# A change to a kernel

A Trainium2 kernel in raw Bass. Each change is traced through the code before it is run; then its result is given, and at the end why.

## The inputs

The reference program's inputs, by name, type and shape:

~~~text
L0_attn_x: float32 [4, 1024, 128]
L0_attn_time_decay: float32 [1, 1, 128]
L0_attn_time_first: float32 [1, 1, 128]
L0_attn_time_mix_k: float32 [1, 1, 128]
L0_attn_time_mix_v: float32 [1, 1, 128]
L0_attn_time_mix_r: float32 [1, 1, 128]
L0_attn_Wk: float32 [128, 128]
L0_attn_Wv: float32 [128, 128]
L0_attn_Wr: float32 [128, 128]
L0_attn_Wo: float32 [128, 128]
L0_ffn_w_gate: int32 [384, 128]
L0_ffn_w_up: int32 [384, 128]
L0_ffn_w_down: int32 [128, 384]
L1_attn_Wq: float32 [128, 128]
L1_attn_bq: float32 [128]
L1_attn_Wk: float32 [128, 128]
L1_attn_bk: float32 [128]
L1_attn_Wv: float32 [128, 128]
L1_attn_bv: float32 [128]
L1_attn_Wo: float32 [128, 128]
L1_attn_bo: float32 [128]
L1_ffn_ln_gamma: float32 [128]
L1_ffn_ln_beta: float32 [128]
L1_ffn_abel_w: float32 [128, 128]
L1_ffn_abel_b: float32 [128]
L1_ffn_moe_gate_w: float32 [128, 8]
L1_ffn_moe_gate_b: float32 [8]
L1_ffn_ew1: float32 [8, 128, 256]
L1_ffn_eb1: float32 [8, 256]
L1_ffn_ew2: float32 [8, 256, 128]
L1_ffn_eb2: float32 [8, 128]
L1_ffn_gens: float32 [3, 128, 128]
L1_ffn_gc_w: float32 [256, 1]
L1_ffn_gc_b: float32 [1]
~~~

## The kernel

This version passes the check below. Parts that the changes do not touch are left out, as marked.

~~~python
from contextlib import ExitStack
import concourse.bass as bass
from concourse import mybir
ALU = mybir.AluOpType
ACT = mybir.ActivationFunctionType
F32 = mybir.dt.float32
F16 = mybir.dt.float16
BF16 = mybir.dt.bfloat16
I32 = mybir.dt.int32
U32 = mybir.dt.uint32
AX = mybir.AxisListType
RMAX = bass.bass_isa.ReduceOp.max
P = 128
TILES = 4
# ... lines 15 to 17 left out
QSCALE = 1.0 / 127.0
WS = 64.0
# ... lines 20 to 27 left out
    before = [v for v in range(u) if MM1_BANK[v] == MM1_BANK[u]]
# ... lines 29 to 31 left out
def after(eng, sem, count):
    if isinstance(count, int) and count <= 0:
        return
    eng.wait_ge(sem, count)
# ... lines 36 to 40 left out
    def __init__(self, eng, sem, per_chunk=0):
        self.eng, self.sem, self.per_chunk = eng, sem, per_chunk
# ... lines 43 to 45 left out
    def link(self, instruction, wait=None):
# ... lines 47 to 87 left out
    def take(self, dims, dt=F32, parts=P):
        n = 1
        for d in dims:
            n *= d
        words = n if dt not in (F16, BF16) else n // 2
        view = self.whole[0:parts, self.used:self.used + words]
        self.used += words
        assert self.used <= self.whole.shape[1], self.used
        if dt != F32:
            view = view.bitcast(dt)
        if len(dims) == 2:
            view = view.rearrange("p (a b) -> p a b", a=dims[0])
        if len(dims) == 3:
            view = view.rearrange("p (a b c) -> p a b c", a=dims[0], b=dims[1])
        return view
def macaron_kernel(nc, ins, out):
    B, T, C = ins["L0_attn_x"].shape
    TOK = B * T
    NCH = TOK // CH
    NT = TOK // P
    HB = ins["L0_ffn_w_gate"].shape[0] // P
    E, _, EH = ins["L1_ffn_ew1"].shape
    EB = EH // P
    NU = E * EB
# ... lines 112 to 114 left out
    with ctx:
# ... lines 116 to 118 left out
        def sem(name):
            return ctx.enter_context(nc.semaphore(name))
        psum = ctx.enter_context(nc.psum_tensor("bank", [P, 8 * CH], F32))
        bank = [psum[:, i * CH:(i + 1) * CH] for i in range(8)]
        X = sb("X", [P, NT * P])
        ident = sb("ident", [P, P])
# ... lines 125 to 144 left out
        ew2hi = sb("ew2hi", [P, NU, P], F16)
        ew2lo = sb("ew2lo", [P, NU, P], F16)
        abhi = sb("abhi", [P, P], F16)
        ablo = sb("ablo", [P, P], F16)
        ebw = sb("ebw", [P, P])
# ... lines 150 to 190 left out
        f0.hlo = a.take([2 * HB, CH], F16)
# ... lines 192 to 215 left out
        sm = Buffers()
        sm.wi = a.take([3, HB * P], I32)
        sm.wf = a.take([3, HB * P])
        sm.wa = a.take([4, P])
        sm.ew1 = a.take([NU, P])
        sm.ew2 = a.take([NU, P])
        sm.ab = a.take([P])
        sm.eb2 = a.take([P], parts=E)
        sm.eb2T = a.take([E])
        sm.G = a.take([NROT, P])
        sm.GT = a.take([NROT, P])
        sm.rr = a.take([NROT, 2 * P])
        sm.ident3 = a.take([NROT, P])
        sm.MT = a.take([P])
        sm.R = a.take([P])
        sm.blkT = a.take([NU // TILES, CH])
        sm.bias = a.take([CH], parts=3)
        sm.bias_left = a.take([2, CH], parts=3)
        sm.bias_part = a.take([3, CH], BF16, parts=3)
        sm.bias_row = a.take([3, CH], parts=3)
        a = Arena(arena)
        mo = Buffers()
        mo.xn = a.take([CH])
        mo.xhi = a.take([2, CH], F16)
        mo.xlo = a.take([2, CH], F16)
        mo.wB = a.take([2, E, CH])
        mo.hw = a.take([4, CH])
        mo.hhi = a.take([8, CH], F16)
        mo.hlo = a.take([8, CH], F16)
        mo.ab = a.take([2, CH])
        mo.dm = a.take([CH])
        mo.r = a.take([CH])
        mo.lgs = a.take([TILES, E])
        mo.top = a.take([TILES, E])
        mo.topi = a.take([TILES, E], U32)
        mo.topf = a.take([TILES, E])
        mo.dtop = a.take([TILES])
        mo.th = a.take([TILES])
# ... lines 254 to 260 stand in the diff
        fl.qk = a.take([2, 2 * CH])
        fl.v = a.take([3, CH])
# ... lines 263 to 281 left out
        fl.oT = a.take([CH])
        fl.qqT = a.take([2, CH])
# ... lines 284 to 289 stand in the diff
        S0.w_ffn0 = sem("setup_w_ffn0")
        S0.w_attn0 = sem("setup_w_attn0")
        S0.w_moe = sem("setup_w_moe")
        S0.w_gens = sem("setup_w_gens")
        S0.w_flow = sem("setup_w_flow")
        S0.consts = sem("setup_consts")
        S0.pool = sem("setup_pool")
        S0.loop_pe = sem("setup_loop_pe")
        S0.pair = sem("setup_pair")
        S0.cast = sem("setup_cast")
        S0.trf = sem("setup_trf")
        S0.f0hi = sem("setup_f0hi")
        S0.decay = sem("setup_decay")
        S0.rest = sem("setup_rest")
        S0.e1hi = sem("setup_e1hi")
        S0.folds = sem("setup_folds")
        S0.small = sem("setup_small")
        S0.small2 = sem("setup_small2")
        S0.eb2T = sem("setup_eb2T")
        S0.g = sem("setup_g")
        S0.eye = sem("setup_eye")
        S0.w_ew2 = sem("setup_w_ew2")
        S0.var0 = sem("setup_var0")
        S0.f0lo = sem("setup_f0lo")
        S0.rots = sem("setup_rots")
        S0.gtp = sem("setup_gtp")
        S0.gt = sem("setup_gt")
        S0.rot = sem("setup_rot")
        S0.hp = sem("setup_hp")
        S0.mtp = sem("setup_mtp")
        S0.mt = sem("setup_mt")
        S0.ft = sem("setup_ft")
        S0.fT = sem("setup_fT")
        S0.fm = sem("setup_fm")
        S0.fhi = sem("setup_fhi")
        S0.flo = sem("setup_flo")
        S0.bias = S0.pool
        S0.bias_rows = sem("setup_bias_rows")
        S0.place = sem("setup_place")
# ... lines 329 to 335 left out
        FF = Semaphores()
        FF.z = sem("ffn_z")
        FF.tr = sem("ffn_tr")
        FF.x = sem("ffn_x")
        FF.xhi = sem("ffn_xhi")
        FF.xlo = sem("ffn_xlo")
        FF.gu = sem("ffn_gu")
        FF.sg = sem("ffn_sg")
        FF.h = sem("ffn_h")
        FF.hhi = sem("ffn_hhi")
        FF.hlo = sem("ffn_hlo")
        FF.down_mm = sem("ffn_down_mm")
        FF.y = sem("ffn_y")
        FF.down = sem("ffn_down")
        TM = Semaphores()
        TM.z = sem("mix_z")
        TM.tr = sem("mix_tr")
# ... lines 353 to 371 left out
        MO = Semaphores()
        MO.z = sem("moe_z")
        MO.tr = sem("moe_tr")
        MO.x = sem("moe_x")
        MO.own = sem("moe_own")
        MO.xhi = sem("moe_xhi")
        MO.xlo = sem("moe_xlo")
        MO.xn = sem("moe_xn")
        MO.logits = sem("moe_logits")
        MO.dtop = sem("moe_dtop")
        MO.th = sem("moe_th")
        MO.wpair = sem("moe_wpair")
        MO.wpT = sem("moe_wpT")
        MO.wT = sem("moe_wT")
        MO.abel_mm = sem("moe_abel_mm")
        MO.abel = sem("moe_abel")
# ... lines 388 to 393 stand in the diff
        MO.hlo = sem("moe_hlo")
        MO.mm2 = sem("moe_mm2")
        MO.dm = sem("moe_dm")
        MO.gate = sem("moe_gate")
        MO.tg = sem("moe_tg")
        MO.zadd = sem("moe_zadd")
        MO.m = sem("moe_m")
        MO.r = sem("moe_r")
        MO.rT = sem("moe_rT")
        FL = Semaphores()
        FL.z = sem("flow_z")
        FL.tr = sem("flow_tr")
# ... lines 406 to 448 left out
        FOLD = Buffers()
        FOLD.m, FOLD.turn, FOLD.small, FOLD.out, FOLD.row = 0, (1, 2, 3, 4), 7, (5, 6), 7
        CREDIT = 1
        def wait_apart(eng, sem, count, word=0):
# ... lines 453 to 460 left out
        def stages(eng, ffn0, mixing, experts, flow, ahead, products=False):
# ... lines 462 to 467 left out
            if products:
                eng.wait_ge(FF.down, NCH)
            else:
                eng.wait_ge(FF.x, NCH + CREDIT)
# ... lines 472 to 479 left out
            if products:
                eng.wait_ge(FF.down, 2 * NCH)
            else:
                eng.wait_ge(FF.x, 2 * NCH + CREDIT)
            eng.wait_ge(S0.flo, NU // TILES + 1)
            eng.wait_ge(S0.fhi, NU // TILES + 1)
# ... lines 486 to 502 left out
        wrows = nc.dram_tensor("wrows", [2, E, CH], F32).ap()
# ... lines 504 to 507 left out
        def _(sp):
            sp.dma_start(sm.G, ins["L1_ffn_gens"].rearrange("r p c -> p r c")).then_inc(S0.w_gens, 16)
# ... lines 510 to 512 left out
            sp.dma_start(sm.wi[:, 2, :], ins["L0_ffn_w_down"]).then_inc(S0.w_ffn0, 16)
            sp.dma_start(X3[:, 0:TILES, :], x_tiles[:, 0:TILES, :]).then_inc(S0.x_first, 16)
            for k, name in enumerate(("Wk", "Wv", "Wr", "Wo")):
                sp.dma_start(sm.wa[:, k, :], ins[f"L0_attn_{name}"]).then_inc(S0.w_attn0, 16)
# ... lines 517 to 523 left out
            for half in (slice(0, NU // 2), slice(NU // 2, NU)):
                sp.dma_start(sm.ew2[:, half, :], ew2_rows[:, half, :]).then_inc(S0.w_ew2, 16)
# ... lines 526 to 539 left out
            for dst, src in moe_loads:
                sp.dma_start(dst, src).then_inc(S0.w_moe, 16)
            for k, name in enumerate(("Wq", "Wk", "Wv", "Wo")):
                sp.dma_start(fw[:, k, :], ins[f"L1_attn_{name}"]).then_inc(S0.w_flow, 16)
            for k, name in enumerate(("bq", "bk", "bv", "bo")):
                for r in range(3):
                    sp.dma_start(sm.bias[r:r + 1, k * P:(k + 1) * P],
                                 ins[f"L1_attn_{name}"].rearrange("(o c) -> o c", o=1)).then_inc(S0.w_flow, 16)
            def routes(c):
# ... lines 549 to 560 stand in the diff
            for c in range(NCH):
                routes(c)
# ... lines 563 to 569 left out
            sp.wait_ge(stored, 16 * NCH)
        @block.gpsimd
        def _(pool):
            def setup():
                pool.memset(ident[:, :], 0.0).then_inc(S0.pool, 1)
                pool.memset(sm.ident3, 0.0).then_inc(S0.pool, 1)
                pool.wait_ge(S0.pool, 1)
                pool.affine_select(out=ident[:, :], in_=ident[:, :], compare_op=ALU.not_equal, fill=1.0, base=0,
# ... lines 578 to 584 left out
                pool.memset(ebw[:, :], 0.0).then_inc(S0.consts, 1)
# ... lines 586 to 632 left out
            def rstd_part(S, number, n):
                def link(instruction):
                    norm_chain.link(instruction)
                split = NCH - LATE[number]
                parts = ((0, 1), (1, 2), (2, split), (split, NCH)) if number != 5 else ((0, 1), (1, 2), (2, 4), (4, 8))
                part = lambda whole: chunk_cols(whole[:, :], slice(*parts[n]), number if number in STRIDED else 0)
                h = part(neghalf)
                if S is MO:
                    link(pool.tensor_tensor(part(rr), part(v2), h, ALU.pow))
                    link(pool.tensor_tensor(part(nbias2), part(nmean), part(rr), ALU.mult))
                else:
                    link(pool.tensor_tensor(part(veps), part(var), part(eps), ALU.add))
                    link(pool.tensor_tensor(part(rstd), part(veps), h, ALU.pow))
                    link(pool.tensor_tensor(part(nbias), part(nmean), part(rstd), ALU.mult))
                pool.memset(pool_spare[:, :], 0.0).then_inc(LN.rstd, 1)
            def keep_part(number, chunks):
# ... lines 649 to 652 left out
                link(pool.tensor_tensor(part(rstd), part(veps), part(neghalf), ALU.pow))
                link(pool.tensor_tensor(part(nbias), part(nmean), part(rstd), ALU.mult))
# ... lines 655 to 669 stand in the diff
                        pool.memset(fl.cum1, FLOW_EPS).then_inc(S.init, 1)
                        pool.memset(fl.cum2, FLOW_EPS).then_inc(S.init, 1)
                    rstd_part(S, number, n)
# ... lines 673 to 678 left out
                if number == 3:
                    pool.wait_ge(S0.small2, 1)
# ... lines 681 to 696 stand in the diff
                def step(i, p, far, lead, mid, lag):
                    o = p * CH
                    if mid:
# ... lines 700 to 710 left out
                            pool.wait_ge(S.sr, i + 1)
                            pool.tensor_tensor(tm.ns, tm.num, tm.sr[:, p, :], ALU.mult).then_inc(S.num, 1)
# ... lines 713 to 719 stand in the diff
                deep_pipeline(pool, first, NCH, step)
            def experts(S, first, number):
                def step(i, p, lead, mid, lag):
                    def low(u):
                        pool.wait_ge(S.hhi, NU * i + u + 1)
                        pool.tensor_tensor(mo.hlo[:, u % 8, :], mo.hw[:, u % 4, :], mo.hhi[:, u % 8, :],
                                           ALU.subtract).then_inc(S.hlo, 1)
                    for u in range(NU):
# ... lines 728 to 769 left out
        def _(act):
            A = act.activation
            def setup():
                act.wait_ge(S0.gtp, 1)
                A(sm.GT.rearrange("p a b -> p (a b)"), bank[6][:, 0:NROT * P], ACT.Copy).then_inc(S0.gt, 1)
                for k in range(3):
                    act.wait_ge(S0.trf, k + 1)
                    A(f0hi[:, k, :], bank[k][:, 0:HB * P], ACT.Copy).then_inc(S0.f0hi, 1)
# ... lines 778 to 785 left out
                normalise(0, 0, FF.z, 0, 1)
                for r in range(NROT):
                    act.wait_ge(S0.gtp, r + 2)
                    A(sm.rr[:, r, P:2 * P], bank[5 + r][:, P:2 * P], ACT.Copy).then_inc(S0.gt, 1)
                act.wait_ge(FF.tr, 1)
                A(f0.xhi[:, 0, :], bank[0][:, :], ACT.Copy).then_inc(FF.xhi, 1)
                act.wait_ge(S0.w_moe, 16 * N_MOE)
                act.wait_ge(S0.folds, 1)
                A(ew1hi[:, :, :], sm.ew1, ACT.Identity, scale=gamma_s[:, 0:1]).then_inc(S0.e1hi, 1)
                A(abhi[:, :], sm.ab, ACT.Identity, scale=gamma_s[:, 0:1]).then_inc(S0.e1hi, 1)
            def fold_a():
                act.wait_ge(S0.small, 1)
                A(sm.eb2T, bank[FOLD.m][:, 0:E], ACT.Copy).then_inc(S0.eb2T, 1)
                for g in range(NU // TILES):
                    act.wait_ge(S0.ft, g + 1)
                    A(sm.blkT[:, g, :], bank[FOLD.turn[g]][:, :], ACT.Copy).then_inc(S0.fT, 1)
                    if g == 0:
                        act.wait_ge(S0.mtp, 1)
                        A(sm.MT, bank[FOLD.m][:, 0:P], ACT.Copy).then_inc(S0.mt, 1)
                    if g == 1:
                        act.wait_ge(S0.mtp, 2)
                        A(sm.R, bank[FOLD.m][:, 0:P], ACT.Copy).then_inc(S0.mt, 1)
            def fold_b(blocks):
# ... lines 809 to 817 stand in the diff
                A(ebw[0:E, :], bank[FOLD.small][0:E, P:2 * P], ACT.Copy, scale=WS).then_inc(S0.fhi, 1)
            def normalise(c, zp, sem, first, number, tiles=range(TILES)):
                scale, bias = (rr, nbias2) if number in (4, 6) else (rstd, nbias)
                parts = (1, 2, 3, 4) if number == 5 else (1, 2, 4)
                if tiles[0] == 0 and isinstance(c, int) and c < first + len(parts):
                    act.wait_ge(LN.rstd, 4 * (number - 1) + parts[c - first])
                for t in tiles:
                    tile = tile_of(c - first, t, number)
                    last = A(Z[:, zp, t * P:(t + 1) * P], X[:, bass.ds(tile * P, P)], ACT.Identity,
                             bias=bias[:, bass.ds(tile, 1)], scale=scale[:, bass.ds(tile, 1)])
# ... lines 828 to 832 left out
            def ffn0(S, first, number):
                def step(i, p, lead, mid, lag):
                    def low(j):
                        act.wait_ge(S.h, HB * i + j + 1)
                        A(f0.hhi[:, HB * p + j, :], f0.h[:, (HB * p + j) % 2, :], ACT.Copy).then_inc(S.hhi, 1)
                    for j in range(HB):
                        if lead and mid and j == HB - 1:
                            act.wait_ge(S.tr, i + 2)
                            A(f0.xhi[:, 1 - p, :], bank[0][:, :], ACT.Copy).then_inc(S.xhi, 1)
                        if mid and not lead and j > 1:
                            low(j - 1)
                        if mid:
                            act.wait_ge(S.gu, HB * i + j + 1)
                            A(f0.sg[:, (HB * p + j) % 2, :], bank[1 + (HB * p + j) % 2][:, :], ACT.Silu,
                              scale=QSCALE).then_inc(S.sg, 1)
# ... lines 848 to 851 left out
                        if lag and j == 1:
                            act.wait_ge(S.down_mm, i)
                            A(f0.y, bank[5][:, :], ACT.Copy).then_inc(S.y, 1)
                        if lead and not mid and j == HB - 1:
# ... lines 856 to 862 stand in the diff
                        fold_b((2, 3))
# ... lines 864 to 866 left out
            def mixing(S, first, number):
                def step(i, p, far, lead, mid, lag):
                    n = 1 - p
                    def decays(m):
                        act.wait_ge(S.d, 2 * (i + 1) + m + 1)
                        for k, sign in enumerate((-1.0, 1.0) if m == 0 else (1.0, -1.0)):
                            A(tm.rl[:, 2 * m + k, :], tm.d[:, m, :], ACT.Relu, scale=sign).then_inc(S.rl, 1)
# ... lines 874 to 876 left out
                        A(tm.ex[:, 4 * n + 2 * m:4 * n + 2 * m + 2, :], tm.rl[:, 2 * m:2 * m + 2, :], ACT.Exp,
                          scale=-1.0).then_inc(S.ex, 1)
                    if far and lead:
                        normalise(i + 2, p, S.z, first, number)
                    if lead:
                        act.preload_act_table_set("natural_log_exp_and_others")
                        decays(0)
                    if far:
                        act.wait_ge(S.tr, i + 3)
                        after(act, S.kv, 3 * (i + 2))
                        o = 1 + p * CH
                        A(tm.XN[:, o:o + CH], bank[0][:, :], ACT.Copy).then_inc(S.xn, 1)
                    if lead:
# ... lines 890 to 895 stand in the diff
                        act.wait_ge(S.dex, 2 * i + 1)
                        A(tm.r0, tm.lnd, ACT.Exp, scale=-1.0).then_inc(S.dex, 1)
# ... lines 898 to 903 left out
            def experts(S, first, number):
                def step(i, p, lead, mid, lag, onward):
                    def high(c, u):
                        act.wait_ge(S.hw, NU * c + u + 1)
                        after(act, S.mm2, NU * c + u - 7)
                        A(mo.hhi[:, u % 8, :], mo.hw[:, u % 4, :], ACT.Copy).then_inc(S.hhi, 1)
                    def copies(i):
                        act.wait_ge(S.tr, i + 2)
                        A(mo.xn, bank[6][:, :], ACT.Copy).then_inc(S.xn, 1)
                        A(mo.xhi[:, 1 - p, :], bank[6][:, :], ACT.Copy).then_inc(S.xhi, 1)
                    for u in range(NU):
                        if mid:
                            act.wait_ge(S.mm1, NU * i + u + 1)
                            A(bank[MM1_BANK[u]][:, :], bank[MM1_BANK[u]][:, :], ACT.Gelu, scale=1.0 / WS,
# ... lines 918 to 926 left out
                        if lag and u == 9:
                            act.wait_ge(S.gate, i)
                            A(bank[6][:, :], bank[6][:, :], ACT.Tanh, scale=0.5, bias=gcbh[:, :]).then_inc(S.tg, 1)
                        if lead and u == 6:
                            act.wait_ge(S.dtop, i + 2)
                            A(mo.th, mo.dtop, ACT.Tanh, scale=0.5).then_inc(S.th, 1)
# ... lines 933 to 941 left out
            def flow(S, first, number):
                def turned_output(c):
                    act.wait_ge(S.oTp, c + 1)
                    after(act, S.out, c)
                    A(fl.oT, bank[4], ACT.Copy).then_inc(S.oT, 1)
# ... lines 947 to 953 left out
                def value_copy(a):
# ... lines 955 to 957 left out
                    A(fl.v[:, a % 3, :], bank[0], ACT.Copy).then_inc(S.v, 1)
                for i in range(-1, NCH + 1):
# ... lines 960 to 963 left out
                    if a < NCH:
                        act.wait_ge(S.tr, a + 1)
                        after(act, S.vp, a)
                        A(fl.xT, bank[1], ACT.Copy).then_inc(S.xT, 1)
                    if i == 0:
                        gates(a)
                    if now:
                        act.preload_act_table_set("natural_log_exp_and_others")
                        act.wait_ge(S.pr2, b + 1)
                        A(fl.cum2, psum[:, 3 * CH:5 * CH], ACT.Copy).then_inc(S.snap2, 1)
# ... lines 974 to 984 left out
                    if now:
                        act.wait_ge(S.rc, b + 1)
                        A(fl.cum3, bank[3][:, 0:TILES * HEADS], ACT.Copy).then_inc(S.snap3, 1)
                    if a + 1 < NCH:
                        normalise(a + 1, (a + 1) % 2, S.z, first, number)
                    if a < NCH:
                        act.wait_ge(S.pr, a + 1)
                        A(fl.cum1, psum[:, CH:3 * CH], ACT.Copy).then_inc(S.snap1, 1)
                    if now:
                        act.wait_ge(S.qqTp, b + 1)
                        after(act, S.oTp, b - 1)
                        A(fl.qqT[:, b % 2, :], bank[3], ACT.Copy).then_inc(S.qqT, 1)
# ... lines 997 to 1000 left out
        def _(dve):
            TS, TT, STT = dve.tensor_scalar, dve.tensor_tensor, dve.scalar_tensor_tensor
            flat = "p a b -> p (a b)"
            halves = "p (a b) -> p a b"
            def setup():
# ... lines 1006 to 1015 left out
                def low(k):
                    dve.wait_ge(S0.f0hi, k + 1)
                    TT(f0lo[:, k, :], bank[k][:, 0:HB * P], f0hi[:, k, :], ALU.subtract).then_inc(S0.f0lo, 1)
# ... lines 1019 to 1036 left out
                for i in range(SQUARINGS):
# ... lines 1038 to 1045 left out
                    if i == SQUARINGS - 3:
                        dve.wait_ge(S0.w_moe, 16 * N_MOE)
                        TS(gamma_s[:, :], gamma[:, :], WS, None, ALU.mult).then_inc(S0.folds, 1)
# ... lines 1049 to 1051 left out
                dve.wait_ge(FF.xhi, 1)
                TT(f0.xlo[:, 0, :], bank[0][:, :], f0.xhi[:, 0, :], ALU.subtract).then_inc(FF.xlo, 1)
                variances(1, False)
                variances(1, True)
# ... lines 1056 to 1062 left out
                STT(out=ew1lo[:, :, :], in0=sm.ew1, scalar=gamma_s[:, 0:1], in1=ew1hi[:, :, :], op0=ALU.mult,
                    op1=ALU.subtract)
                STT(out=ablo[:, :], in0=sm.ab, scalar=gamma_s[:, 0:1], in1=abhi[:, :], op0=ALU.mult,
                    op1=ALU.subtract)
# ... lines 1067 to 1069 left out
            def fold_a():
                small = bank[FOLD.row]
                dve.wait_ge(S0.small2, 1)
                dve.tensor_copy(gate_b4[:, :, :], small[:, 0:E].rearrange("p (o e) -> p o e", o=1)
                                .to_broadcast([P, TILES, E]))
# ... lines 1075 to 1080 stand in the diff
                    last = dve.bn_stats(stats[:, bass.ds(tile, 1), :], X[:, bass.ds(tile * P, P)])
                last.then_inc(LN.bn, 1)
            norm_chain = Chain(dve, LN.dve)
            def variances(number, last):
                split = NCH - LATE[number]
                chunks = slice(split, NCH) if last else slice(1 if number == 1 else 0, split)
                dve.wait_ge(LN.bn, NCH * number - 1 - (0 if last else LATE[number]))
                variance_of(chunks, number if number == 6 else 0, LN.var, number in (4, 6))
            def variance_of(chunks, number, sem, twice=False):
# ... lines 1090 to 1093 left out
                TT(m, col(1), col(4), ALU.subtract).then_inc(LN.dve, 1)
                TT(v, col(2), col(5), ALU.add).then_inc(LN.dve, 1)
                norm_chain.n += 2
                link(STT(out=nm, in0=col(1), scalar=-1.0, in1=col(4), op0=ALU.mult, op1=ALU.subtract))
                TS(nm, nm, 0.5, None, ALU.mult).then_inc(LN.dve, 1)
                norm_chain.n += 1
                link(STT(out=m, in0=m, scalar=0.25, in1=m, op0=ALU.mult, op1=ALU.mult))
                last = STT(out=v, in0=v, scalar=1.0 / P, in1=m, op0=ALU.mult, op1=ALU.add)
# ... lines 1102 to 1112 left out
            def add_to_x(c, first, in0, scalar, sem, number=0):
# ... lines 1114 to 1117 left out
                STT(out=xc, in0=in0, scalar=scalar, in1=xc, op0=ALU.mult, op1=ALU.add).then_inc(sem, 1)
# ... lines 1119 to 1128 left out
            def ffn0(S, first, number):
                if first == 0:
                    dve.memset(spare[:, 1:2], 0.0).then_inc(S.x, CREDIT)
                def step(i, p, lead, mid, lag):
                    if mid:
                        for j in range(HB):
                            if lead and j == HB - 1:
                                dve.wait_ge(S.xhi, i + 2)
                                TT(f0.xlo[:, 1 - p, :], bank[0][:, :], f0.xhi[:, 1 - p, :], ALU.subtract)\
# ... lines 1138 to 1140 left out
                            after(dve, S.hlo, HB * i + j - 1)
                            STT(out=f0.h[:, u, :], in0=bank[3 + u][:, :], scalar=QSCALE, in1=f0.sg[:, u, :],
                                op0=ALU.mult, op1=ALU.mult).then_inc(S.h, 1)
                            if not lead and j == 1:
                                variances(number + 1, False)
                    if lead and not mid:
                        dve.wait_ge(S.xhi, i + 2)
                        TT(f0.xlo[:, 1 - p, :], bank[0][:, :], f0.xhi[:, 1 - p, :], ALU.subtract)\
                            .then_inc(S.xlo, 1)
                    if lag:
                        dve.wait_ge(S.down, i)
                        add_to_x(i - 1, first, bank[7][:, :], 0.5 * QSCALE, S.x)
                        if mid and not lead:
                            u = HB * p + HB - 1
                            dve.wait_ge(S.hhi, HB * i + HB)
                            dve.wait_ge(S.hlo, HB * i + HB - 1)
                            TT(f0.hlo[:, u, :], f0.h[:, u % 2, :], f0.hhi[:, u, :], ALU.subtract).then_inc(S.hlo, 1)
                        if not mid and number == 1:
                            mixing_init()
# ... lines 1160 to 1166 stand in the diff
                dve.wait_ge(S.init, 1)
                dve.memset(spare[:, 1:2], 0.0).then_inc(S.x, CREDIT)
                def step(i, p, far, lead, mid, lag):
                    n, o = 1 - p, p * CH
                    if lead:
# ... lines 1172 to 1178 left out
                        STT(out=tm.d[:, 0, :], in0=tm.PM[:, before], scalar=w, in1=k, op0=ALU.add,
                            op1=ALU.subtract).then_inc(S.d, 1)
                        STT(out=tm.d[:, 1, :], in0=k, scalar=u, in1=tm.PM[:, before], op0=ALU.add,
                            op1=ALU.subtract).then_inc(S.d, 1)
                    if lag:
# ... lines 1184 to 1186 left out
                        if mid and not lead:
                            variances(number + 1, False)
# ... lines 1189 to 1226 left out
            def experts(S, first, number):
# ... lines 1228 to 1231 left out
                def step(i, p, lead, mid, lag):
# ... lines 1233 to 1235 left out
                    for u in range(NU):
                        if lag and u == 3:
                            dve.wait_ge(S.mm2, NU * i)
                            dve.wait_ge(S.abel, i)
                            STT(out=mo.dm, in0=bank[5][:, :], scalar=0.5 / WS, in1=mo.ab[:, n, :],
                                op0=ALU.mult, op1=ALU.subtract).then_inc(S.dm, 1)
                        if mid:
                            dve.wait_ge(S.gelu, NU * i + u + 1)
                            if u % (2 * EB) == 0:
                                dve.wait_ge(S.wB[u // (2 * EB)], 16 * i + 16)
                            after(dve, S.hlo, NU * i + u - 3)
                            TT(mo.hw[:, u % 4, :], bank[MM1_BANK[u]][:, :], mo.wB[:, p, u // EB, :], ALU.mult)\
                                .then_inc(S.hw, 1)
                        if lead and u == 3:
                            dve.wait_ge(S.xhi, i + 2)
                            TT(mo.xlo[:, n, :], bank[6][:, :], mo.xhi[:, n, :], ALU.subtract).then_inc(S.xlo, 1)
# ... lines 1252 to 1259 left out
                            if u == ZADD[-1]:
                                last.then_inc(S.zadd, 1)
# ... lines 1262 to 1268 stand in the diff
                                op1=ALU.mult).then_inc(S.m, 1)
                            dve.wait_ge(S.m, i)
                            STT(out=mo.r, in0=bank[6][:, :], scalar=0.5, in1=mo.ab[:, n, :], op0=ALU.mult,
                                op1=ALU.add).then_inc(S.r, 1)
                        if lead and u == 4:
# ... lines 1274 to 1280 left out
                            TT(mo.dtop.rearrange("p (t o) -> p t o", o=1), mo.top[:, :, 0:1], mo.top[:, :, 1:2],
                               ALU.subtract).then_inc(S.dtop, 1)
# ... lines 1283 to 1286 left out
                        if lead and u == 6:
# ... lines 1288 to 1291 left out
                            own.link(TT(mo.diff, mo.eq[:, 0, :, :], mo.eq[:, 1, :, :], ALU.subtract))
                        if lead and u == 7:
# ... lines 1294 to 1297 left out
                            TT(mo.wd, mo.wd, mo.sum, ALU.add).then_inc(S.wpair, 1)
# ... lines 1299 to 1306 left out
            def flow(S, first, number):
# ... lines 1308 to 1323 left out
                def row_dots(count, x, cum, out, sem_pr, sem):
                    STT(out=fl.pr, in0=x, scalar=FLOW_EPS, in1=cum, op0=ALU.add, op1=ALU.mult).then_inc(sem_pr, 1)
# ... lines 1326 to 1332 left out
                    tile_stats(c, number)
                dve.wait_ge(S0.place, 1)
# ... lines 1335 to 1342 stand in the diff
                    if 1 <= c < NCH - 1:
                        leave(c - 1)
# ... lines 1345 to 1350 stand in the diff
                        dve.wait_ge(S.ccp, b + 1)
                        dve.reciprocal(fl.rc, bank[3][:, 0:G]).then_inc(S.rc, 1)
                        dve.wait_ge(S.rc, b + 1)
                        after(dve, S.kc, b)
                        STT(out=fl.comp, in0=fl.cs, scalar=place[:, b:b + 1], in1=fl.rc, op0=ALU.mult, op1=ALU.mult)\
# ... lines 1356 to 1386 left out
        def _(pe):
            mm, tr = pe.matmul, pe.transpose
# ... lines 1389 to 1392 left out
            def setup():
# ... lines 1394 to 1399 left out
                for n in range(TAYLOR - 1):
                    for r in range(NROT):
                        pe.wait_ge(S0.rot, NROT * n + r + 1)
                        mm(bank[5 + r][:, 0:P], sm.GT[:, r, :], rot(r), start=True, stop=True).then_inc(S0.hp, 1)
# ... lines 1404 to 1413 left out
                for r in range(NROT):
                    pe.wait_ge(S0.rot, NROT * (TAYLOR - 1) + r + 1)
                    tr(bank[5 + r][:, P:2 * P], rot(r), ident[:, :]).then_inc(S0.gtp, 1)
                for i in range(SQUARINGS):
                    for r in range(NROT):
                        pe.wait_ge(S0.pair if i else S0.gt, NROT * (i - 1) + r + 1 if i else r + 2)
                        mm(bank[5 + r][:, 0:P], rotT(r), rot(r), start=True, stop=True)
                        mm(bank[5 + r][:, P:2 * P], rot(r), rotT(r), start=True, stop=True).then_inc(S0.loop_pe, 1)
# ... lines 1422 to 1427 left out
            def fold_a():
                pe.wait_ge(S0.w_moe, 16 * N_MOE)
                tr(bank[FOLD.m][:, 0:E], sm.eb2, ident[0:E, 0:E]).then_inc(S0.small, 1)
                pe.wait_ge(S0.w_ew2, 32)
                for g in range(NU // TILES):
                    for n in range(TILES):
                        last = tr(bank[FOLD.turn[g]][:, n * P:(n + 1) * P], sm.ew2[:, TILES * g + n, :], ident[:, :])
                    last.then_inc(S0.ft, 1)
                    if g == 0:
                        pe.wait_ge(S0.rots, NROT)
                        pe.wait_ge(S0.eb2T, 1)
                        mm(bank[FOLD.m][:, 0:P], rot(1), rotT(0), start=True, stop=True).then_inc(S0.mtp, 1)
                    if g == 1:
                        pe.wait_ge(S0.mt, 1)
                        mm(bank[FOLD.m][:, 0:P], sm.MT, rot(2), start=True, stop=True).then_inc(S0.mtp, 1)
            def fold_small():
                small = bank[FOLD.row]
                pe.wait_ge(S0.w_moe, 16 * N_MOE)
                pe.wait_ge(S0.folds, 2)
                mm(small[:, 0:E], ones[:, :], gate_b[:, :], start=True, stop=False, skip_group_check=True)
                mm(small[:, 0:E], beta_all[:, :], gate_w[:, :], start=False, stop=True, skip_group_check=True)
                mm(small[:, E:E + 1], ones[:, :], gcb[:, :], start=True, stop=True)
                for u in range(NU):
                    mm(small[:, 2 * E + u:2 * E + u + 1], sm.ew1[:, u, :], beta[:, 0:1], start=True, stop=True)
                mm(small[:, 2 * E + NU:2 * E + NU + 1], sm.ab, beta[:, 0:1], start=True, stop=True)\
                    .then_inc(S0.small2, 1)
            def fold_b(blocks):
# ... lines 1455 to 1461 stand in the diff
                    last.then_inc(S0.fm, 1)
                if blocks[0] == 0:
                    return
                pe.wait_ge(TM.x, NCH + CREDIT)
                mm(bank[FOLD.small][0:E, P:2 * P], sm.eb2T, sm.R, start=True, stop=True).then_inc(S0.fm, 1)
            def keep_busy(n, to):
                w = f0hi[:, :, :].rearrange("p a b -> p (a b)")
                for _ in range(n):
                    mm(bank[to][:, :], w[:, 0:P], w[:, P:P + CH], start=True, stop=True, skip_group_check=True)
            def turn_chunk(z, zp, sem_z, value, sem_out, to=0):
                pe.wait_ge(sem_z, value)
                for t in range(TILES):
                    last = tr(bank[to][:, t * P:(t + 1) * P], z[:, zp, t * P:(t + 1) * P], ident[:, :])
                last.then_inc(sem_out, 1)
            def ffn0(S, first, number):
                def step(i, p, lead, mid, lag):
                    for j in range(HB):
                        if mid:
# ... lines 1480 to 1486 left out
                                             f0.xlo[:, p, :])
# ... lines 1488 to 1494 stand in the diff
                                w = slice(m * P, (m + 1) * P)
                                last = three(bank[5][:, :], f0hi[:, 2, w], f0lo[:, 2, w], f0.hhi[:, u, :],
                                             f0.hlo[:, u, :], start=(m == 0), stop=(m == HB - 1))
# ... lines 1498 to 1500 left out
                        if lead and j == 1:
                            turn_chunk(Z, 1 - p, S.z, i + 2, S.tr)
                    if number == 3 and lead and not mid:
                        keep_busy(6, 4)
                    if number == 3 and mid and not lag:
                        fold_b((2, 3))
                    if lag:
                        pe.wait_ge(S.y, i)
                        after(pe, S.x, i - 1 + CREDIT)
                        for t in range(TILES):
                            tok = slice(t * P, (t + 1) * P)
                            last = tr(bank[7][:, tok], f0.y[:, tok], ident[:, :])
# ... lines 1513 to 1516 left out
            def mixing(S, first, number):
                def step(i, p, far, lead, mid, lag):
# ... lines 1519 to 1539 left out
                    if far:
# ... lines 1541 to 1544 left out
                        for m in (0, 2, 1):
# ... lines 1546 to 1552 left out
                            mm(to, wnow[:, m, :], tm.XN[:, o + 1:o + 1 + CH], start=True, stop=False)
                            mm(to, wlast[:, m, :], tm.XN[:, o:o + CH], start=False, stop=True).then_inc(S.kv, 1)
# ... lines 1555 to 1557 left out
            def experts(S, first, number):
                TAIL = {0: (10,), 1: (11, 12), 2: (13, 14), 3: (15,)}
                def step(i, p, lead, mid, lag):
                    n = 1 - p
                    def second(c, cp, u):
# ... lines 1563 to 1572 stand in the diff
                                pe.wait_ge(S.xlo, i + 1)
                            if u == 5 and not lag:
                                keep_busy(8, 5)
                            after(pe, S.hw, NU * i + bank_free(u))
                            three(bank[MM1_BANK[u]][:, :], ew1hi[:, u, :], ew1lo[:, u, :], mo.xhi[:, p, :],
                                  mo.xlo[:, p, :]).then_inc(S.mm1, 1)
                        for v in TAIL.get(u, ()) if lag else ():
# ... lines 1580 to 1582 left out
                        if lead and u == 1:
                            after(pe, S.x, i)
                            turn_chunk(Z, n, S.z, i + 2, S.tr, 6)
                        if lag and u == 8:
# ... lines 1587 to 1589 left out
                            mm(bank[6][:, :], gate_ab[:, :], mo.ab[:, n, :], start=True, stop=False,
                               skip_group_check=True)
                            pe.wait_ge(S.dm, i)
                            mm(bank[6][:, :], gate_dm[:, :], mo.dm, start=False, stop=True,
                               skip_group_check=True).then_inc(S.gate, 1)
                        if lead and u == 3:
                            pe.wait_ge(S.xn, i + 2)
                            if mid:
                                pe.wait_ge(S.wT, i + 1)
                            elif number == 4:
                                pe.wait_ge(FF.x, 2 * NCH + CREDIT)
                            after(pe, S.abel, i)
                            for t in range(TILES):
                                last = mm(bank[7][:, t * E:(t + 1) * E], mo.xn[:, t * P:(t + 1) * P], gate_g[:, :],
                                          start=True, stop=True)
                            last.then_inc(S.logits, 1)
                        if lag and u == 13:
# ... lines 1607 to 1609 left out
                            for t in range(TILES):
                                tok = slice(t * P, (t + 1) * P)
                                last = tr(bank[6][:, tok], mo.r[:, tok], ident[:, :])
                            last.then_inc(S.rT, 1)
                        if lead and u == 10:
# ... lines 1615 to 1623 stand in the diff
                            three(bank[7][:, :], abhi[:, :], ablo[:, :], mo.xhi[:, p, :], mo.xlo[:, p, :])\
                                .then_inc(S.abel_mm, 1)
                pipeline(pe, first, NCH, step)
            def flow(S, first, number):
# ... lines 1628 to 1631 left out
                def add(dst, w, x, start, stop):
                    return mm(dst, w, x, start=start, stop=stop, skip_group_check=True)
                def states(c, b):
                    pe.wait_ge(S.kv, TILES * c + b + 1)
                    for h in range(2):
                        after(pe, S.prod, 2 * (TILES * c + b) + h - 1)
                        mm(bank[5 + h], until[:, :], fl.kv[:, b, h * CH:(h + 1) * CH], start=True, stop=True)\
# ... lines 1639 to 1794 left out
~~~

## The check

Each version is built for the chip and then run in the instruction-level simulator with its race detector on. The run must end, and the outputs must be finite and agree with the reference within bounds. A version can fail by a data race, a semaphore race, a deadlock, NaN or inf, wrong values, a read of memory that it has not written, or a refusal by the build. The simulator fills memory that was never written with NaN and refuses most reads of bytes that still belong to an earlier tile.

## Change 1, to the kernel above

~~~diff
--- before.py
+++ after.py
@@ -254,7 +254,8 @@
         mo.eq = a.take([2, TILES, E])
         mo.sum = a.take([TILES, E])
         mo.diff = a.take([TILES, E])
-        mo.wd = a.take([TILES, E])
+        mo.wde = a.take([E, TILES])
+        mo.wd = mo.wde.rearrange("p e t -> p t e")
         a = Arena(arena)
         fl = Buffers()
         fl.xT = a.take([CH])
@@ -284,6 +285,7 @@
         fl.bdm = a.take([2, CH])
         a.used = max(a.used, TM_WORDS)
         mo.wT = a.take([2, CH])
+        mo.wrow = a.take([2, P], parts=E * TILES)
         S0 = Semaphores()
         S0.x_first = sem("setup_x_first")
         S0.x_rest = sem("setup_x_rest")
@@ -388,6 +390,7 @@
         MO.mm1 = sem("moe_mm1")
         MO.gelu = sem("moe_gelu")
         MO.wd = sem("moe_wd")
+        MO.wback = sem("moe_wback")
         MO.wB = [sem(f"moe_wB{k}") for k in range(E // 2)]
         MO.hw = sem("moe_hw")
         MO.hhi = sem("moe_hhi")
@@ -549,12 +552,14 @@
                 sp.wait_ge(MO.wT, c + 1)
                 for k in range(E // 2):
                     after(sp, MO.wB[k], 16 * c)
-                sp.dma_start(wrows[c % 2], mo.wT[0:E, c % 2, :]).then_inc(MO.wd, 16)
+                sp.dma_start(wrows[c % 2].rearrange("e (t k) -> (e t) k", k=P), mo.wrow[:, c % 2, :])\
+                    .then_inc(MO.wd, 16)
                 sp.wait_ge(MO.wd, 16 * (c + 1))
                 after(sp, MO.hw, NU * (c - 1))
                 for k in range(E // 2):
                     sp.dma_start(mo.wB[:, c % 2, 2 * k:2 * k + 2, :],
                                  wrows[c % 2, 2 * k:2 * k + 2, :].partition_broadcast(P)).then_inc(MO.wB[k], 16)
+                sp.dma_start(mo.wT[0:E, c % 2, :], wrows[c % 2]).then_inc(MO.wback, 16)
             def store(c):
                 sp.wait_ge(MO.x, c + (NCH + 1 + CREDIT))
                 sp.dma_start(out_parts[:, :, c:c + 1, :], X4[:, :, c:c + 1, :]).then_inc(stored, 16)
@@ -655,15 +660,8 @@
                 link(pool.tensor_scalar(part(keep), part(rstd), 0.5, 1.0, ALU.mult, ALU.add))
                 link(pool.tensor_scalar(part(shift), part(nbias), 0.5, None, ALU.mult))
                 pool.memset(pool_spare[:, :], 0.0).then_inc(LN.keep, 1)
-            def low_fold(blocks):
-                for g in blocks:
-                    pool.wait_ge(S0.fhi, g + 1)
-                    pool.tensor_tensor(ew2lo[:, TILES * g:TILES * g + TILES, :].rearrange("p a b -> p (a b)"),
-                                       sm.blkT[:, g, :],
-                                       ew2hi[:, TILES * g:TILES * g + TILES, :].rearrange("p a b -> p (a b)"),
-                                       ALU.subtract).then_inc(S0.flo, 1)
             def ahead(S, first, number):
-                for n in range({1: 1, 3: 2}.get(number, 0), 4):
+                for n in range({1: 1, 3: 1}.get(number, 0), 4):
                     pool.wait_ge(LN.var, 2 * number - (n < 3))
                     if number == 5 and n == 2:
                         pool.wait_ge(MO.rT, NCH)
@@ -681,16 +679,12 @@
                     pool.memset(mo.wT, 0.0)
             def ffn0(S, first, number):
                 def step(i, p, lead, mid, lag):
-                    if number == 3 and mid and not lead:
-                        low_fold((2, 3))
                     if mid:
                         for j in range(HB if lead else HB - 1):
                             u = HB * p + j
                             pool.wait_ge(S.hhi, HB * i + j + 1)
                             pool.tensor_tensor(f0.hlo[:, u, :], f0.h[:, u % 2, :], f0.hhi[:, u, :],
                                                ALU.subtract).then_inc(S.hlo, 1)
-                        if number == 3 and not lag:
-                            low_fold((0, 1))
                 pipeline(pool, first, NCH, step, led=number == 1)
             def mixing(S, first, number):
                 pool.wait_ge(S.init, 1)
@@ -713,7 +707,6 @@
                         else:
                             pool.wait_ge(LN.var, 2 * number + 1)
                             rstd_part(FF, number + 1, 0)
-                            rstd_part(FF, number + 1, 1)
                         pool.wait_ge(S.num, 3 * i + 2)
                         pool.wait_ge(S.dex, 2 * i + 2)
                         pool.tensor_tensor(tm.y0, tm.ns, tm.r0, ALU.mult).then_inc(S.num, 1)
@@ -809,9 +802,8 @@
                 for g in blocks:
                     act.wait_ge(S0.fm, g + 1)
                     A(ew2hi[:, TILES * g:TILES * g + TILES, :].rearrange("p a b -> p (a b)"),
-                      bank[FOLD.out[g % 2]][:, :], ACT.Copy, scale=WS)
-                    A(sm.blkT[:, g, :], bank[FOLD.out[g % 2]][:, :], ACT.Copy, scale=WS).then_inc(S0.fhi, 1)
-                if blocks[0] == 0:
+                      bank[FOLD.out[g % 2]][:, :], ACT.Copy, scale=WS).then_inc(S0.fhi, 1)
+                if blocks[-1] < NU // TILES - 1:
                     return
                 act.wait_ge(S0.fm, NU // TILES + 1)
                 act.wait_ge(S0.consts, N_CONST)
@@ -856,7 +848,7 @@
                             act.wait_ge(S.tr, i + 2)
                             A(f0.xhi[:, 1 - p, :], bank[0][:, :], ACT.Copy).then_inc(S.xhi, 1)
                     if number == 3 and lead and not mid:
-                        fold_b((0, 1))
+                        fold_b((1,))
                     if mid:
                         low(HB - 1)
                     if number == 3 and mid and not lag:
@@ -890,6 +882,8 @@
                         decays(1)
                     if mid and not lead:
                         fold_a()
+                        act.preload_act_table_set("natural_log_exp_and_others")
+                        fold_b((0,))
                     if mid:
                         act.wait_ge(S.den, i + 1)
                         A(tm.lnd, tm.den, ACT.Ln).then_inc(S.dex, 1)
@@ -1075,6 +1069,13 @@
                 TS(gcbh[:, :], small[:, E:E + 1], 0.5, None, ALU.mult)
                 TT(eb1[:, :], eb1[:, :], small[:, 2 * E:2 * E + NU], ALU.add)
                 TT(abel_b[:, :], abel_b[:, :], small[:, 2 * E + NU:2 * E + NU + 1], ALU.add).then_inc(S0.flo, 1)
+            def fold_low(blocks):
+                for g in blocks:
+                    dve.wait_ge(S0.fhi, g + 1)
+                    STT(out=ew2lo[:, TILES * g:TILES * g + TILES, :].rearrange("p a b -> p (a b)"),
+                        in0=bank[FOLD.out[g % 2]][:, :], scalar=WS,
+                        in1=ew2hi[:, TILES * g:TILES * g + TILES, :].rearrange("p a b -> p (a b)"),
+                        op0=ALU.mult, op1=ALU.subtract).then_inc(S0.flo, 1)
             def tile_stats(c, number=0):
                 for t in range(TILES):
                     tile = tile_of(c, t, number)
@@ -1160,7 +1161,10 @@
                         wait_apart(dve, S.x, i + CREDIT)
                         tile_stats(i - 1 - first)
                     if lead and not mid and number == 3:
+                        fold_low((0, 1))
                         last_norm(number)
+                    if mid and not lag and number == 3:
+                        fold_low((2, 3))
                 pipeline(dve, first, NCH, step, led=number == 1)
             def mixing(S, first, number):
                 w, u = wneg[:, 0:1], tvec[:, 1:2]
@@ -1262,7 +1266,7 @@
                         if lead and u == 10:
                             dve.wait_ge(S.wpT, i + 2)
                             after(dve, S.wd, 16 * i)
-                            dve.tensor_copy(mo.wT[0:E, n, :], bank[7][0:E, :]).then_inc(S.wT, 1)
+                            dve.tensor_copy(mo.wrow[:, n, :], bank[7][0:E * TILES, 0:P]).then_inc(S.wT, 1)
                         if lag and u == 10:
                             dve.wait_ge(S.tg, i)
                             STT(out=bank[6][:, :], in0=bank[6][:, :], scalar=1.0, in1=mo.dm, op0=ALU.add,
@@ -1335,8 +1339,6 @@
                 for i in range(-1, NCH + 1):
                     a, b, c = i + 1, i, i - 1
                     now = 0 <= b < NCH
-                    if b == NCH:
-                        variances(number + 1, False)
                     if 0 <= c:
                         turn(c, 0)
                         turn(c, 1)
@@ -1345,6 +1347,8 @@
                     if now:
                         dve.wait_ge(S.c2, b + 1)
                         row_dots(b + 1, fl.qk[:, b % 2, :], psum[:, 3 * CH:5 * CH], fl.con, S.pr2, S.con)
+                    if b == NCH - 1:
+                        variances(number + 1, False)
                     if 0 <= c and b != NCH - 1:
                         turn(c, 2)
                     if now:
@@ -1455,7 +1459,8 @@
                 pe.wait_ge(S0.mt, 2)
                 for g in blocks:
                     pe.wait_ge(S0.fT, g + 1)
-                    after(pe, S0.fhi, g - 1)
+                    if g > 1:
+                        pe.wait_ge(S0.flo, g)
                     for n in range(TILES):
                         last = mm(bank[FOLD.out[g % 2]][:, n * P:(n + 1) * P], sm.blkT[:, g, n * P:(n + 1) * P],
                                   sm.R, start=True, stop=True)
@@ -1488,7 +1493,7 @@
                             last.then_inc(S.gu, 1)
                         if lag and j == 1:
                             if number == 3:
-                                pe.wait_ge(S0.fhi, 3)
+                                pe.wait_ge(S0.flo, 4)
                             for m in range(HB):
                                 pe.wait_ge(S.hlo, HB * i + m + 1 - HB)
                                 u = HB * (1 - p) + m
@@ -1563,10 +1568,12 @@
                         pe.wait_ge(S.hlo, NU * c + u + 1)
                         if u == 0:
                             after(pe, S.dm, c)
-                            mm(bank[5][:, :], ebw[:, :], mo.wT[:, cp, :], start=True, stop=False,
+                        if u == NU // 2:
+                            pe.wait_ge(S.wback, 16 * c + 16)
+                            mm(bank[5][:, :], ebw[:, :], mo.wT[:, cp, :], start=False, stop=False,
                                skip_group_check=True)
                         three(bank[5][:, :], ew2hi[:, u, :], ew2lo[:, u, :], mo.hhi[:, u % 8, :],
-                              mo.hlo[:, u % 8, :], start=False, stop=(u == NU - 1)).then_inc(S.mm2, 1)
+                              mo.hlo[:, u % 8, :], start=(u == 0), stop=(u == NU - 1)).then_inc(S.mm2, 1)
                     for u in range(NU):
                         if mid:
                             if u == 0:
@@ -1615,9 +1622,8 @@
                             if not mid:
                                 keep_busy(9, 2)
                             pe.wait_ge(S.wpair, i + 2)
-                            for t in range(TILES):
-                                last = tr(bank[7][0:E, t * P:(t + 1) * P], mo.wd[:, t, :], ident[:, :])
-                            last.then_inc(S.wpT, 1)
+                            tr(bank[7][0:E * TILES, 0:P], mo.wde.rearrange("p e t -> p (e t)"), ident[:, :])\
+                                .then_inc(S.wpT, 1)
                         if mid and u == 12:
                             if lead:
                                 pe.wait_ge(S.wT, i + 2)
~~~

### Trace

1. Hunks in order.
   - `mo.wde` is [E, TILES], with `mo.wd` a permuted view of it.
   - New `mo.wrow` has E*TILES partitions and 2x128 words. New semaphore `MO.wback`.
   - `routes`: stores `mo.wrow` to `wrows`, and a new DMA loads `wrows` into `mo.wT[0:E]`.
   - Pool: `low_fold` and its two calls go; `ahead` starts at 1 for number 3; one `rstd_part(FF, number + 1, 1)` goes.
   - ACT `fold_b`: one write per block, split into (1,) in ffn0 and (0,) in mixing.
   - DVE: new `fold_low` on `bank[FOLD.out]` (5, 6).
   - DVE: `wT` copy becomes a `wrow` copy; `variances` moves in flow.
   - PE: `fold_b` waits on `S0.flo`; ffn0 waits flo 4; the bias matmul moves to u = NU//2 behind `MO.wback`; one transpose replaces four.

2. Shapes. NU is 16 (TAIL ends at 15) and E*TILES must fit 128 partitions. `mo.wde` flattens to [128, E*TILES], so `tr(bank[7][0:E * TILES, 0:P], ...)` writes row e*TILES+t, column k. The store uses `"e (t k) -> (e t) k"`, the same row order. Values match the former layout. `mo.wd` permutes only free dimensions, which is legal for DVE. The added space is 256 words; the arena total cannot be formed from the printed lines.

3. Bias accumulation. `three(..., start=(u == 0))` opens bank 5, and the bias matmul at u = 8 is `start=False, stop=False`. It covers the same columns, so it adds. The Trainium skill's PSUM page says a matmul without `first_mm` accumulates where the bits are set, and the u = 0 product set them. Rows of `mo.wT` above E still come from `pool.memset(mo.wT, 0.0)`. This closes.

4. Fold counters. DVE `fold_a` raises `S0.flo` once, then each block once: after block g it is g+2. PE block 2 waits flo 2 (block 0 has left bank 5) and block 3 waits flo 3 (block 1 has left bank 6). ffn0 waits flo 4, so block 2 has left bank 5 before its down product. The stage wait `NU // TILES + 1` = 5 equals one plus four blocks. `fhi` still gets one per block plus the ebw copy. ACT reads each bank before its `fhi` increment, and DVE reads after it, so those readers do not collide.

5. Does ACT's earlier `fold_b((0,))` block? It needs `S0.fm` 1, which needs fT 1 and mt 2 from the `fold_a` just before it on ACT. The PE call site for blocks 0 and 1 is left out; no printed line shows a cycle.

6. Norm moves. The `rstd_part` for n = 1 leaves mixing and enters `ahead` as `range(1, 4)` for number 3, so `LN.rstd` still gets four increments. The flow `variances` wait needs own-engine `tile_stats` counts; LATE and part of `leave` are left out. At both old and new place the printed `leave(c - 1)` has run up to NCH-3, so the printed count is unchanged.

7. `wrow` reuse. DVE writes chunk i+1 after `after(dve, S.wd, 16 * i)`, which covers the store of chunk i-1 from the same half. SP waits `MO.wd` 16*(c+1) before the next store, so that count is never shared by two stores in flight.

8. `mo.wT` reuse. The load for chunk c overwrites the half read by the bias matmul of chunk c-2. SP waits `MO.wT` c+1, raised by DVE after the PE transpose at u = 10 of step c-1. The matmul for c-2 is earlier on PE: TAIL holds only 10 to 15, so product 8 belongs to step c-2. The Trainium skill's TensorE page has matmuls complete in program order. The old read is finished.

9. Is each `MO.wback` value tied to one load? PE waits 16c+16 at product 8 of chunk c. The increments are one 16 per `routes(c)`. The question is whether load c+1 can be issued while load c is unfinished and PE has not passed that wait.

10. What holds `routes(c+1)`: `MO.wT` c+2; `MO.wB[k]` 16(c+1); `MO.wd` 16(c+2); `MO.hw` NU*c. None is `MO.wback`. The `MO.wB` wait covers the broadcast loads issued before load c, not load c itself. `MO.hw` NU*c covers only chunk c-1.

11. `MO.wT` c+2 comes from the transpose at `lead and u == 10` of step c. Where is product 8 of chunk c relative to it? TAIL leaves products 0 to 9 inside step c, and products start late: product 0 waits `S.dm` c, which DVE makes only after `MO.mm2` NU*c, meaning after product 15 of c-1 at u = 3; `keep_busy(8, 5)` also fills bank 5 at u = 5 before it is opened. One product a trip up to u = 15 places product 8 at u = 14. The exact call is left out, but this spacing puts the wait after the transpose.

12. Run by hand, c = 0. Load 0 is issued and climbs toward 16. In step 0, at u = 10, PE transposes chunk 1; DVE raises wT to 2; SP sees wB at 16, stores, waits wd 32, passes hw 0, issues wB loads and load 1, with no wait for load 0. PE at u = 14 waits wback >= 16. That value can be formed by partial increments of load 0 plus those of load 1. The middle trip c = 1 is the same with 32 against load 2. In the last chunk of a pass no following lead exists, so this path is absent there.

13. Does the shared queue close it? The Trainium skill's DMA page says completion is not FIFO per issuing engine and that two DMAs in flight on one semaphore can satisfy a wait before the first has landed. So no. For `MO.wB`, `after(sp, MO.wB[k], 16 * c)` supplies exactly this order; `MO.wback` has no counterpart.

14. Weighing. Values, accumulation and fold counts agree. The fault is the wait `S.wback, 16 * c + 16`, which increments of load c and load c+1 can both meet. It is present on the ordering graph for every chunk that has a following lead. A data race on `mo.wT` would be its consequence, so a semaphore race is forecast first. The hidden placement of product 8 and of PE's first fold leave some doubt.

Verdict before the run: it fails with a semaphore race (chance of passing: 22 in 100).

### Result

The version failed with a semaphore race.

~~~text
SemaphoreRace: SP (I-121) increments semaphore 198:moe_wback from 16 to 32 and is not ordered after PE (I-8422)'s wait for it >= 16, which can be met by SP (I-109) (incremented it to 16) and also by this update: on hardware the wait may pass after either.
~~~

## Trying a fix

Steps 10 to 13 found it: PE (I-8422)'s wait for 16 is chunk 0's, SP (I-109) is load 0, and SP (I-121), from 16 to 32, is load 1. Each load needs an SP wait for its predecessor's full `MO.wback` count.

~~~diff
--- before.py
+++ after.py
@@ -560,4 +560,5 @@
                     sp.dma_start(mo.wB[:, c % 2, 2 * k:2 * k + 2, :],
                                  wrows[c % 2, 2 * k:2 * k + 2, :].partition_broadcast(P)).then_inc(MO.wB[k], 16)
+                after(sp, MO.wback, 16 * c)
                 sp.dma_start(mo.wT[0:E, c % 2, :], wrows[c % 2]).then_inc(MO.wback, 16)
             def store(c):
~~~

Load c+1 now follows the 16 * (c + 1) that PE's wait counted, so its increment is ordered. The wait needs only an issued load, so it adds no cycle; it also finishes load c's read before store c+2 reuses that half of `wrows`. Counts and space stay unchanged. What remains is a later fault the first one hid, likely in the second experts pass or the moved flow variances, whose lines are partly left out. Chance of passing: 85 in 100.

The patched version passed the check.

The pass bears out the forecast. Each `MO.wback` increment is now ordered after those PE's wait counted: a cure, not run on a chip. The same wait could stand beside the `MO.wB` waits. "Each load needs an SP wait for its predecessor's" count is too strong: ordering after PE's wait also suffices. The forecast's likely later fault, guessed at left-out lines, did not appear.

## Why change 1 failed

For a wait for at least a count, a later increment is safe when it is ordered after the wait or after the increments that the wait counted; load c+1 had neither. The message shows the fault. The Trainium skill's DMA page warns of sharing a semaphore: two DMAs in flight on one semaphore can fill the count early. Whether a chip could be harmed was not run. Before the change, DVE's `tensor_copy` wrote `mo.wT` and raised `S.wT`, so no DMA count was involved.

The trace in hindsight. The forecast was right, and for the reason the message gives. Steps 10 and 12 decided it, and both hold: they list the waits of `routes(c+1)`, find no `MO.wback` among them, and run c = 0 by hand.

Step 11 rested on left-out lines for the call that places product 8. The message settles the point that mattered, that nothing orders load 1 after PE's wait, though not the exact trip. Step 5's open doubt about PE's call of `fold_b` for blocks 0 and 1, and step 2's unformed space total, are settled for the checker by the patched version, which passed with both unchanged.

To carry over. When a change adds a DMA in a per-chunk loop with its own semaphore, and the consumer waits for each chunk's count, check that each issue after the first is ordered after the previous load's full count or after the consumer's wait for that load. Here, for the checker, the waits on the neighbouring DMAs' semaphores did not supply this.
